# A change to a kernel

A Trainium2 kernel in Tile for eight cores. Each change is traced through the code before it is run; then its result is given, and at the end why.

## The inputs

From the reference program:

~~~python
kernel_name = 'mk_macaron_d2_jaxref_r4_25161d'
~~~

The reference program's inputs, by name, type and shape, before any split over the cores:

~~~text
L0_attn_x: bfloat16 [4, 512, 512]
L0_attn_qkv: bfloat16 [512, 1536]
L0_attn_o_proj: bfloat16 [512, 512]
L0_attn_gamma: bfloat16 [512]
L0_attn_beta: bfloat16 [512]
L0_ffn_W1: bfloat16 [2048, 512]
L0_ffn_W2: bfloat16 [512, 2048]
L0_ffn_W3: bfloat16 [2048, 512]
L1_attn_B: bfloat16 [256, 512]
L1_attn_C: bfloat16 [512, 256]
L1_attn_D: bfloat16 [512]
L1_ffn_gate_w: bfloat16 [1408, 512]
L1_ffn_up_w: bfloat16 [1408, 512]
L1_ffn_down_w: bfloat16 [512, 1408]
L1_ffn_gate_s: bfloat16 [1408]
L1_ffn_up_s: bfloat16 [1408]
L1_ffn_down_s: bfloat16 [512]
~~~

## The kernel

This version passes the check below.

~~~python
import numpy as np
import ml_dtypes
import concourse.bass as bass
from concourse import mybir
from concourse.masks import make_identity
from concourse.replica_groups import get_hbm_peer
BF = mybir.dt.bfloat16
F32 = mybir.dt.float32
ALU = mybir.AluOpType
ACT = mybir.ActivationFunctionType
AX = mybir.AxisListType
P = 128
D = 512
EPS = 1e-5
MASKED = -1e30
ALL = ("core_a", "core_b", "hbm")
GROUPS = [list(range(8))]
def input_shard_spec():
    return {
        "L0_attn_x": (("core_a", "core_b"), None, None),
        "L0_ffn_W1": (ALL, None),
        "L0_ffn_W2": (ALL, None),
        "L0_ffn_W3": (ALL, None),
        "L0_attn_o_proj": (None, "hbm"),
        "L1_attn_B": (ALL, None),
        "L1_attn_C": (ALL, None),
        "L1_ffn_gate_w": (ALL, None),
        "L1_ffn_up_w": (ALL, None),
        "L1_ffn_down_w": (ALL, None),
        "L1_ffn_gate_s": (ALL,),
        "L1_ffn_up_s": (ALL,),
        "L1_ffn_down_s": (ALL,),
    }
def _hadamard(n):
    h = np.ones((1, 1), np.float32)
    while h.shape[0] < n:
        h = np.block([[h, h], [h, -h]])
    return h
def _tables():
    had = _hadamard(P)
    had16 = np.kron(np.eye(8, dtype=np.float32), _hadamard(16))
    const = np.concatenate([had, had16], axis=1).astype(ml_dtypes.bfloat16)
    tri = np.where(np.arange(P)[None, :] <= np.arange(P)[:, None], 0.0, MASKED)
    zero = np.zeros((P, P))
    dead = np.full((P, P), MASKED)
    rows = []
    for h in range(2):
        rows.append(
            np.concatenate(
                [tri, zero if h else dead, zero, tri, zero, dead if h else zero], axis=1
            )
        )
    mask = np.concatenate(rows, axis=0).astype(ml_dtypes.bfloat16)
    return const, mask
def kernel(tc, ins, outs):
    nc = tc.nc
    out = outs[0]
    ins = {k: v[tuple(slice(None) for _ in v.shape)] for k, v in ins.items()}
    const_np, mask_np = _tables()
    const_d = nc.inline_tensor(const_np, name="k_const")
    mask_d = nc.inline_tensor(mask_np, name="k_mask")
    import contextlib
    with contextlib.ExitStack() as es:
        wp = es.enter_context(tc.sbuf_pool(name="wp", bufs=1))
        sp = es.enter_context(tc.sbuf_pool(name="sp", bufs=2))
        ps = es.enter_context(tc.psum_pool(name="ps", bufs=2))
        def psum(tag, shape, dt=F32):
            return ps.tile(shape, dt, name=f"ps_{tag}", tag=tag)
        es.enter_context(tc.manual_schedule())
        ident_t = wp.tile([P, P], BF, name="ident")
        make_identity(nc, ident_t[:])
        ident = ident_t[:]
        w1n = wp.tile([P, 2, D], BF, name="w1n", tag="w1n")
        w3n = wp.tile([P, 2, D], BF, name="w3n", tag="w3n")
        const = wp.tile([P, 2 * P], BF, name="const")
        had = const[:, 0:P]
        had16 = const[:, P : 2 * P]
        x_in = ins["L0_attn_x"]
        xb = [wp.tile([P, D], BF, name=f"xb{t}") for t in range(2)]
        nc.sync.dma_start(out=w1n[:, 0, :], in_=ins["L0_ffn_W1"][0:P, :])
        nc.scalar.dma_start(out=w3n[:, 0, :], in_=ins["L0_ffn_W3"][0:P, :])
        nc.scalar.dma_start(out=w1n[:, 1, :], in_=ins["L0_ffn_W1"][P : 2 * P, :])
        pid_sp = nc.sync.partition_id()
        h_sp, dk_sp = nc.sync.snap(pid_sp % 2), nc.sync.snap(pid_sp // 2)
        nc.sync.dma_start(out=xb[0][:], in_=x_in[0, bass.ds(h_sp * P, P), :])
        nc.sync.dma_start(out=xb[1][:], in_=x_in[0, bass.ds(384 - h_sp * P, P), :])
        nc.scalar.dma_start(out=w3n[:, 1, :], in_=ins["L0_ffn_W3"][P : 2 * P, :])
        nc.scalar.dma_start(out=const[:], in_=const_d[:, :])
        half2 = wp.tile([P, 2], F32, name="half2")
        nc.gpsimd.memset(half2[:], -0.5)
        half = half2[:, 0:1]
        srow = wp.tile([16, P], BF, name="srow")
        nc.gpsimd.memset(srow[:], 0.0)
        m13 = [wp.tile([P, 1024], BF, name=f"m13_{k}", tag=f"m13_{k}") for k in range(2)]
        W1a = wp.tile([P, 8, 4, P], BF, name="W1a")
        W3a = wp.tile([P, 8, 4, P], BF, name="W3a")
        W13 = wp.tile([P, 8, 2, 4, P], BF, name="W13")
        m2 = wp.tile([P, 16, 64], BF, name="m2")
        W2g = wp.tile([P, 8, 16, 64], BF, name="W2g")
        NI = 176
        mgu = wp.tile([P, 8, NI], BF, name="mgu")
        GU = wp.tile([P, 8, 8, NI], BF, name="GU")
        NM = 1472
        mm = wp.tile([P, NM], BF, name="mm")
        MM = wp.tile([P, 8, NM], BF, name="MM")
        kvp = [wp.tile([P, 8, P], BF, name=f"kvp{t}") for t in range(2)]
        oall = [wp.tile([P, 8, D], BF, name=f"oall{t}") for t in range(2)]
        shared = [W1a[:], W3a[:], W13[:], W2g[:], GU[:], MM[:]] + [w[:] for w in kvp + oall]
        cc = es.enter_context(tc.collective(replica_groups=GROUPS, shared_outs=shared, sems=15))
        flat = "R p f -> S p R f"
        def gather(i, dst, src, acq):
            inc = cc.remote_dma_broadcast_einops(dst, src, remote_sem=cc.sems[i], repeat=flat)
            cc.wait_inc(cc.sems[i], inc, acquire=[acq])
        qkv = ins["L0_attn_qkv"]
        wqv = wp.tile([P, 3 * D], BF, name="wqv", tag="wqv")
        wo = wp.tile([P, 4, 256], BF, name="wo")
        nc.sync.dma_start(out=srow[0:4, :], in_=ins["L0_attn_gamma"].rearrange("(k p) -> k p", p=P))
        nc.sync.dma_start(out=srow[4:8, :], in_=ins["L0_attn_beta"].rearrange("(k p) -> k p", p=P))
        nc.sync.dma_start(out=srow[12:13, 0:64], in_=ins["L1_ffn_down_s"].unsqueeze(0))
        for w, nm in enumerate(("gate", "up")):
            ss = ins[f"L1_ffn_{nm}_s"].unsqueeze(0)
            nc.sync.dma_start(out=srow[8 + 2 * w : 9 + 2 * w, :], in_=ss[:, 0:P])
            nc.sync.dma_start(out=srow[9 + 2 * w : 10 + 2 * w, 0:48], in_=ss[:, P:NI])
        w2n = wp.tile([P, 8, P], BF, name="w2n", tag="w2n")
        wk = wp.tile([P, 2, D], BF, name="wk", tag="wk")
        dnn = wp.tile([64, 1408], BF, name="dnn")
        bn_ = wp.tile([32, D], BF, name="bn_")
        cn_ = wp.tile([64, 256], BF, name="cn_")
        gun = wp.tile([P, 4, D], BF, name="gun")
        mask = wp.tile([P, 768], BF, name="mask")
        dvec = wp.tile([P, D], BF, name="dvec")
        def second_loads():
            nc.gpsimd.memset(w2n[0:1, 0:1, 0:1], 0.0)
            nc.sync.dma_start(
                out=w2n[:], in_=ins["L0_ffn_W2"].flatten().rearrange("(j p l) -> p j l", j=8, p=P)
            )
            nc.sync.dma_start(out=wqv[:], in_=qkv[bass.ds(dk_sp * P, P), :])
            nc.sync.dma_start(out=wo[:], in_=ins["L0_attn_o_proj"].rearrange("(k p) n -> p k n", p=P))
            nc.sync.dma_start(
                out=wk[:], in_=qkv[bass.ds(h_sp * 256, 256), D : 2 * D].rearrange("(k p) n -> p k n", p=P)
            )
            nc.sync.dma_start(out=dnn[:], in_=ins["L1_ffn_down_w"][:, :])
            nc.sync.dma_start(out=bn_[:], in_=ins["L1_attn_B"][:, :])
            nc.sync.dma_start(out=cn_[:], in_=ins["L1_attn_C"][:, :])
        def third_loads():
            nc.gpsimd.memset(gun[0:1, 0:1, 0:1], 0.0)
            for w, nm in enumerate(("gate", "up")):
                src = ins[f"L1_ffn_{nm}_w"]
                nc.sync.dma_start(out=gun[:, 2 * w, :], in_=src[0:P, :])
                nc.sync.dma_start(out=gun[0:48, 2 * w + 1, :], in_=src[P:NI, :])
            nc.sync.dma_start(out=mask[:], in_=mask_d[bass.ds(h_sp * P, P), :])
        def late_loads():
            nc.gpsimd.memset(dvec[0:1, 0:1], 0.0)
            nc.sync.dma_start(out=dvec[:], in_=ins["L1_attn_D"].partition_broadcast(P))
        def half_stats(st, x, h):
            nc.vector.bn_stats(out=st[:, h, :], in_=x[:, h * 256 : (h + 1) * 256])
        def new_stats(t):
            return sp.tile([P, 2, 6], F32, name=f"st{t}")
        def ln_start(st, attn=False):
            mv = sp.tile([P, 2], F32, name="mv")
            nc.vector.bn_aggr(out=mv[:], in_=st[:])
            ve = sp.tile([P, 2], F32, name="ve")
            n = 1
            if attn:
                nc.vector.tensor_scalar(
                    out=ve[:, 0:1], in0=mv[:, 1:2], scalar1=1.0 + EPS, scalar2=EPS * EPS, op0=ALU.mult, op1=ALU.add
                )
                n = 2
            nc.vector.tensor_scalar(
                out=ve[:, n - 1 : n], in0=mv[:, 1:2], scalar1=EPS, scalar2=None, op0=ALU.add
            )
            r = sp.tile([P, 2], F32, name="r")
            nc.gpsimd.tensor_tensor(out=r[:, 0:n], in0=ve[:, 0:n], in1=half2[:, 0:n], op=ALU.pow)
            return mv, r
        def normalize(x, mv, r):
            z = sp.tile([P, D], BF, name="z")
            nc.vector.tensor_scalar(
                out=z[:], in0=x, scalar1=mv[:, 0:1], scalar2=r[:, 0:1], op0=ALU.subtract, op1=ALU.mult
            )
            return z
        def transpose(z):
            pt = psum("tp", [P, 4, P], BF)
            for k in range(4):
                nc.tensor.transpose(pt[:, k, :], z[:, k * P : (k + 1) * P], ident)
            return pt
        def ln_T(x, st, t):
            yield 0, 0, 0
            mv, r = ln_start(st)
            yield 0, 2.1, 0
            z = normalize(x, mv, r)
            yield 0.3, 1.2, 0
            pt = transpose(z)
            zT = sp.tile([P, 4, P], BF, name=f"zT{t}")
            nc.vector.tensor_copy(zT[:], pt[:])
            return z, zT
        def up(zT, nchunk, lhs, t, nb=None):
            hid = wp.tile([P, 16, P], BF, name=f"hid{t}", tag=f"hid{t}")
            groups = [(c, min(4, nchunk - c)) for c in range(0, nchunk, 4)]
            order = [(i, w) for i in range(len(groups)) for w in range(2)]
            if nb:
                order[0:4] = [(0, 0), (1, 0), (0, 1), (1, 1)]
            s = {}
            lat = 0.6
            for i, w in order:
                c0, n = groups[i]
                yield n * 0.265, lat, nb[w if i < 2 else 2] if nb else 0, 1
                lat = 0
                dst = psum("gu"[w], [P, 4, P])
                for j in range(n):
                    for k in range(4):
                        nc.tensor.matmul(
                            dst[:, j, :], lhsT=lhs(c0 + j, w, k), rhs=zT[:, k, :],
                            start=k == 0, stop=k == 3,
                        )
                if w == 0:
                    s[i] = sp.tile([P, 4, P], BF, name=f"s{t}")
                    nc.scalar.activation(s[i][:, 0:n, :], dst[:, 0:n, :], ACT.Silu)
                    continue
                nc.vector.tensor_tensor(
                    out=hid[:, c0 : c0 + n, :], in0=s[i][:, 0:n, :], in1=dst[:, 0:n, :], op=ALU.mult
                )
            return hid
        def ffn(x, zT, which, stage, t, nb=None, last=False, hook=None):
            n = 16 if which == 0 else 11
            lhs, rhs = (lhs0, rhs0) if which == 0 else (lhs1, rhs1)
            hid = yield from up(zT, n, lhs, t, nb)
            y = sp.tile([P, D], BF if last else F32, name=f"x{stage}_{t}", tag=f"xl{t}" if last else f"x{t}")
            for h in range(2):
                cols = slice(h * 256, (h + 1) * 256)
                for c0 in range(0, n, 8):
                    m = min(8, n - c0)
                    yield m * 0.132, 0, nb[3] if nb else 0, 1
                    if c0 == 0:
                        acc = psum("acc", [P, 256])
                    for c in range(c0, c0 + m):
                        nc.tensor.matmul(
                            acc[:], lhsT=hid[:, c, :], rhs=rhs(c, h), start=c == 0, stop=c == n - 1
                        )
                    if hook:
                        hook(2 * h + c0 // 8)
                yield 0, 0, 0
                nc.vector.tensor_tensor(out=y[:, cols], in0=acc[:], in1=x[:, cols], op=ALU.add)
                if last:
                    yield from store(y, t, h)
                else:
                    if h == 0:
                        st = new_stats(t)
                    half_stats(st, y, h)
            return None if last else (y[:], st)
        scal = wp.tile([P, 16], F32, name="scal")
        gus = scal[:, 8:12].rearrange("p (w q) -> p w q", w=2)
        dns = scal[0:64, 12:13]
        def prep():
            for hk in range(2):
                yield 0.9, 0, 0
                pt = psum("tp", [P, 8, P], BF)
                for w, src in enumerate((w1n, w3n)):
                    for dk in range(4):
                        nc.tensor.transpose(
                            pt[:, w * 4 + dk, :], src[:, hk, dk * P : (dk + 1) * P], ident
                        )
                nc.vector.tensor_copy(m13[hk][:, 0:512], pt[:, 0:4, :].rearrange("p a b -> p (a b)"))
                nc.scalar.copy(m13[hk][:, 512:1024], pt[:, 4:8, :].rearrange("p a b -> p (a b)"))
                if hk == 0:
                    for w, wt in enumerate((W1a, W3a)):
                        gather(
                            (0, 13)[w], wt[:].rearrange("p r b c -> p r (b c)"),
                            m13[0][:, 512 * w : 512 * w + 512], wt[:],
                        )
                    second_loads()
            fqv = wp.tile([P, 8, P], BF, name="fqv")
            fk = wp.tile([P, 4, 2, P], BF, name="fk")
            yield 0, 0, T_G1
            gather(1, W13[:].rearrange("p r a b c -> p r (a b c)"), m13[1][:], W13[:])
            yield 0.8, 0, T_W2N
            t1 = wp.tile([P, 8, P], BF, name="t1", tag="t1")
            for hf in range(2):
                pt = psum("acc", [P, 4, P])
                for j in range(4):
                    nc.tensor.matmul(
                        pt[:, j, :], lhsT=w2n[:, hf * 4 + j, :], rhs=had16, start=True, stop=True
                    )
                (nc.vector.tensor_copy if hf else nc.scalar.copy)(t1[:, hf * 4 : hf * 4 + 4, :], pt[:])
            yield 0.8, 0.7, 0
            w2scale = 0.5 / float(np.sqrt(2048.0))
            for hf in range(2):
                pt = psum("acc", [P, 4, 8, 16])
                nc.tensor.matmul(
                    pt[:].rearrange("p j d c -> p (j d c)"),
                    lhsT=had,
                    rhs=t1[:, hf * 4 : hf * 4 + 4, :].rearrange("p j k -> p (j k)"),
                    start=True,
                    stop=True,
                )
                dst = m2[:, :, hf * 32 : (hf + 1) * 32].rearrange("p c (j d) -> p j d c", j=4)
                for j in range(4):
                    if j % 2:
                        nc.vector.tensor_scalar(
                            out=dst[:, j], in0=pt[:, j], scalar1=w2scale, scalar2=None, op0=ALU.mult
                        )
                    else:
                        nc.scalar.mul(dst[:, j], pt[:, j], w2scale)
            gather(2, W2g[:].rearrange("p r c d -> p r (c d)"), m2[:].rearrange("p c d -> p (c d)"), W2g[:])
            third_loads()
            yield 0.9, 0, T_WQV
            pt = psum("tp", [P, 8, P], BF)
            for j in range(4):
                nc.tensor.transpose(pt[:, j, :], wqv[:, j * P : (j + 1) * P], ident)
                nc.tensor.transpose(pt[:, 4 + j, :], wqv[:, 2 * D + j * P : 2 * D + (j + 1) * P], ident)
            nc.vector.tensor_copy(fqv[:], pt[:])
            yield 0.05, 0, T_SROW
            pt = psum("tp", [P, 16], BF)
            nc.tensor.transpose(pt[:], srow[:], ident[0:16, 0:16])
            nc.vector.tensor_copy(scal[:], pt[:])
            yield 0.8, 0, T_WK
            pt = psum("tp", [P, 4, 2, P], BF)
            for j in range(4):
                for e in range(2):
                    nc.tensor.transpose(pt[:, j, e, :], wk[:, e, j * P : (j + 1) * P], ident)
            nc.vector.tensor_copy(fk[:], pt[:])
            yield 0, 0, T_DN
            dsc = wp.tile([64, 1408], BF, name="dsc", tag="wqv")
            dview = dnn[:].rearrange("p (r i) -> p r i", r=8)
            dns2 = wp.tile([64, 1], F32, name="dns2")
            nc.vector.tensor_scalar(out=dns2[:], in0=dns, scalar1=0.5, scalar2=None, op0=ALU.mult)
            nc.vector.tensor_scalar(
                out=dsc[:, 0:1024].rearrange("p (r i) -> p r i", r=8), in0=dview[:, :, 0:P],
                scalar1=dns2[:], scalar2=None, op0=ALU.mult,
            )
            nc.vector.tensor_scalar(
                out=dsc[:, 1024:1408].rearrange("p (r i) -> p r i", r=8), in0=dview[:, :, P:NI],
                scalar1=dns2[:], scalar2=None, op0=ALU.mult,
            )
            yield 0.9, 0.7, 0
            pt = psum("acc", [P, 2, 256])
            for j in range(4):
                nc.tensor.matmul(
                    pt[:, 0, :], lhsT=fqv[:, j, :], rhs=fk[:, j].rearrange("p e n -> p (e n)"),
                    start=j == 0, stop=j == 3,
                )
            for j in range(4):
                nc.tensor.matmul(pt[:, 1, :], lhsT=fqv[:, 4 + j, :], rhs=wo[:, j, :], start=j == 0, stop=j == 3)
            nc.scalar.copy(mm[:, 960:NM], pt[:].rearrange("p a b -> p (a b)"))
            yield 0.8, 0, 0
            pt = psum("tp", [P, 11, 64], BF)
            for k in range(11):
                nc.tensor.transpose(pt[:, k, :], dsc[:, k * P : (k + 1) * P], ident[0:64, 0:64])
            nc.vector.tensor_copy(mm[:, 0:704], pt[:].rearrange("p a b -> p (a b)"))
            pt = psum("tp", [P, 256], BF)
            for k in range(4):
                nc.tensor.transpose(
                    pt[:, k * 32 : (k + 1) * 32], bn_[:, k * P : (k + 1) * P], ident[0:32, 0:32]
                )
            for k in range(2):
                nc.tensor.transpose(
                    pt[:, 128 + k * 64 : 192 + k * 64], cn_[:, k * P : (k + 1) * P], ident[0:64, 0:64]
                )
            nc.vector.tensor_copy(mm[:, 704:960], pt[:])
            gather(3, MM[:], mm[:], MM[:])
            late_loads()
            yield 0, 0, T_GU
            for w in range(2):
                for q, n in ((0, P), (1, 48)):
                    nc.vector.tensor_scalar(
                        out=gun[0:n, 2 * w + q, :], in0=gun[0:n, 2 * w + q, :],
                        scalar1=gus[0:n, w, q : q + 1], scalar2=None, op0=ALU.mult,
                    )
            yield 0, 1.0, 0
            for w in range(2):
                for q, n in ((0, P), (1, 48)):
                    yield 0.25, 0, 0
                    pt = psum("tp", [P, 4, P], BF)
                    for dk in range(4):
                        nc.tensor.transpose(
                            pt[:, dk, 0:n], gun[0:n, 2 * w + q, dk * P : (dk + 1) * P], ident[0:n, 0:n]
                        )
                    (nc.vector.tensor_copy if q else nc.scalar.copy)(
                        mgu[:, 4 * w : 4 * w + 4, q * P : q * P + n], pt[:, :, 0:n]
                    )
            while not exchanged:
                yield 0, 0.3, 0
            gather(4, GU[:].rearrange("p r k i -> p r (k i)"), mgu[:].rearrange("p k i -> p (k i)"), GU[:])
        DN = MM[:, :, 0:704].rearrange("p r (k d) -> p k r d", k=11)
        BT = MM[:, :, 704:832].rearrange("p r (k n) -> p k r n", k=4)
        CT = MM[:, :, 832:960].rearrange("p r (k d) -> p k r d", k=2)
        BTc = wp.tile([P, 4, 8, 32], BF, name="BTc", tag="wk")
        BTf = BTc[:].rearrange("p k r n -> p k (r n)")
        GT = wp.tile([P, 8, 8, 48], BF, name="GT")
        GTf = GT[:].rearrange("p k r i -> p k (r i)")
        def a_lhs(k, m):
            return MM[:, 2 * k + m // 2, 960 + (m % 2) * P : 1088 + (m % 2) * P]
        def m_rhs(k):
            return MM[:, 2 * k : 2 * k + 2, 1216:NM]
        def lhs0(c, w, k):
            if c < 8:
                return (W1a, W3a)[w][:, c, k, :]
            return W13[:, c - 8, w, k, :]
        def rhs0(c, h):
            return W2g[:, 4 * h : 4 * h + 4, 2 * (c % 8) + c // 8, :]
        def lhs1(c, w, k):
            if c < 8:
                return GU[:, c, 4 * w + k, 0:P]
            return GTf[:, 4 * w + k, (c - 8) * P : (c - 7) * P]
        def rhs1(c, h):
            return DN[:, c, 4 * h : 4 * h + 4]
        kv = [wp.tile([P, 8, P], BF, name=f"kv{t}", tag=("w2n", "t1")[t]) for t in range(2)]
        exchanged = []
        def exchange(t):
            for arm in tc.SwitchCoreId([mybir.EngineType.Pool], n=128):
                peer = get_hbm_peer(arm.pa)
                for i in range(2):
                    cols = slice(4 * i, 4 * i + 4)
                    cc.remote_dma(
                        kvp[t][:, cols], kv[t][:, cols], remote_sem=cc.sems[5 + 2 * t + i], pid=peer.peer_pid,
                        routing_id=peer.peer_routing_id, dma_engine_mask=peer.peer_dma_mask,
                    )
            for i in range(2):
                cc.wait_inc(
                    cc.sems[5 + 2 * t + i], 16, acquire=[kvp[t][:, 4 * i : 4 * i + 4]], expected_ns=2500
                )
            exchanged.append(t)
        def attn(x, st, t):
            yield 0, 0, 0
            mv, r = ln_start(st, attn=True)
            yield 0, 2.1, 0
            z = normalize(x, mv, r)
            yield 0.3, 0.75, T_MM
            pt = transpose(z)
            for k in range(4):
                if k % 2:
                    nc.scalar.activation(
                        kv[t][:, k, :], pt[:, k, :], ACT.Identity, bias=scal[:, 4 + k : 5 + k],
                        scale=scal[:, k : k + 1],
                    )
                else:
                    nc.vector.tensor_scalar(
                        out=kv[t][:, k, :], in0=pt[:, k, :], scalar1=scal[:, k : k + 1],
                        scalar2=scal[:, 4 + k : 5 + k], op0=ALU.mult, op1=ALU.add,
                    )
            yield 0.9, 0.8, 0
            pq = psum("g", [P, 4, P])
            for m in range(4):
                for k in range(4):
                    nc.tensor.matmul(
                        pq[:, m, :], lhsT=a_lhs(k, m), rhs=kv[t][:, k, :], start=k == 0, stop=k == 3
                    )
            q = sp.tile([P, 4, P], BF, name="qT")
            nc.vector.tensor_scalar(
                out=q[:], in0=pq[:], scalar1=1.0 / float(np.sqrt(512.0)), scalar2=None, op0=ALU.mult
            )
            yield 0.9, 0, 0
            pv = psum("u", [P, D])
            for k in range(4):
                nc.tensor.matmul(pv[:], lhsT=kv[t][:, k, :], rhs=m_rhs(k), start=k == 0, stop=k == 3)
            nc.scalar.copy(kv[t][:, 4:8, :].rearrange("p a b -> p (a b)"), pv[:])
            exchange(t)
            z1 = sp.tile([P, D], F32, name="z1", tag="tmpf")
            nc.vector.tensor_scalar(
                out=z1[:], in0=x, scalar1=mv[:, 0:1], scalar2=r[:, 1:2], op0=ALU.subtract, op1=ALU.mult
            )
            xz = wp.tile([P, D], F32, name=f"xz{t}", tag=("w1n", "w3n")[t])
            nc.gpsimd.tensor_tensor(out=xz[:], in0=x, in1=z1[:], op=ALU.add)
            keys = [kv[0], kvp[0]] if t == 0 else [kv[0], kv[1], kvp[0], kvp[1]]
            nk = len(keys)
            mk = mask[:, 0:256] if t == 0 else mask[:, 256:768]
            sps = psum("u", [P, 4, P])
            for i, kt in enumerate(keys):
                yield 0.27, 0, 0
                for k in range(4):
                    nc.tensor.matmul(
                        sps[:, i, :], lhsT=q[:, k, :], rhs=kt[:, k, :], start=k == 0, stop=k == 3
                    )
            yield 0, 0, 0
            sm = sp.tile([P, 4, P], F32, name="sm", tag="tmpf")
            nc.vector.tensor_tensor(
                out=sm[:, 0:nk, :], in0=sps[:, 0:nk, :],
                in1=mk.rearrange("p (a b) -> p a b", b=P), op=ALU.add,
            )
            nm = sp.tile([P, 1], F32, name="nm")
            nc.vector.reduce_max(
                out=nm[:], in_=sm[:, 0:nk, :].rearrange("p a b -> p (a b)"), axis=AX.X, negate=True
            )
            yield 0, 1.3, 0
            pr = sp.tile([P, 4, P], BF, name="pr")
            rsum = sp.tile([P, 1], F32, name="rsum")
            nc.scalar.activation(pr[:, 0:nk, :], sm[:, 0:nk, :], ACT.Exp, bias=nm[:], accum_out=rsum[:])
            yield nk * 0.07, 0.8, 0
            ppt = psum("tp", [P, 4, P], BF)
            for i in range(nk):
                nc.tensor.transpose(ppt[:, i, :], pr[:, i, :], ident)
            prT = sp.tile([P, 4, P], BF, name="prT")
            nc.vector.tensor_copy(prT[:, 0:nk, :], ppt[:, 0:nk, :])
            rinv = sp.tile([P, 1], F32, name="rinv")
            nc.vector.reciprocal(out=rinv[:], in_=rsum[:])
            y = sp.tile([P, D], F32, name=f"x2_{t}", tag=f"x{t}")
            lat = 0.6
            for h in range(2):
                cols = slice(h * 256, (h + 1) * 256)
                yield nk * 0.13, lat, 0
                lat = 0
                acc = psum("acc", [P, 256])
                for i, kt in enumerate(keys):
                    nc.tensor.matmul(
                        acc[:], lhsT=prT[:, i, :],
                        rhs=kt[:, 4 + 2 * h : 6 + 2 * h, :].rearrange("p a b -> p (a b)"),
                        start=i == 0, stop=i == nk - 1,
                    )
                yield 0, 0, 0
                nc.vector.scalar_tensor_tensor(
                    out=y[:, cols], in0=acc[:], scalar=rinv[:], in1=xz[:, cols], op0=ALU.mult, op1=ALU.add
                )
                if h == 0:
                    st = new_stats(t)
                half_stats(st, y, h)
            return y[:], st
        def ssm(x, st, t):
            z, zT = yield from ln_T(x, st, t)
            dz = sp.tile([P, D], F32, name="dz", tag="tmpf")
            nc.gpsimd.tensor_tensor(out=dz[:], in0=z[:], in1=dvec[:], op=ALU.mult)
            xd = wp.tile([P, D], F32, name="xd", tag=("w1n", "w3n")[t])
            nc.gpsimd.tensor_tensor(out=xd[:], in0=dz[:], in1=x, op=ALU.add)
            yield 0.53, 0.6, 0
            pst = psum("g", [P, 4, P])
            for m in range(2):
                for k in range(4):
                    nc.tensor.matmul(
                        pst[:, m, :], lhsT=BTf[:, k, m * P : (m + 1) * P], rhs=zT[:, k, :],
                        start=k == 0, stop=k == 3,
                    )
            stt = sp.tile([P, 2, P], BF, name="stt")
            nc.scalar.activation(stt[:], pst[:, 0:2, :], ACT.Tanh)
            y = sp.tile([P, D], F32, name=f"x5_{t}", tag=f"x{t}")
            lat = 0.5
            for h in range(2):
                cols = slice(h * 256, (h + 1) * 256)
                yield 0.27, lat, 0
                lat = 0
                acc = psum("acc", [P, 256])
                for m in range(2):
                    nc.tensor.matmul(
                        acc[:], lhsT=stt[:, m, :], rhs=CT[:, m, 4 * h : 4 * h + 4], start=m == 0, stop=m == 1
                    )
                yield 0, 0, 0
                nc.vector.tensor_tensor(out=y[:, cols], in0=acc[:], in1=xd[:, cols], op=ALU.add)
                if h == 0:
                    st = new_stats(t)
                half_stats(st, y, h)
            return y[:], st
        def store(y, t, h):
            yield 0, 0, 0
            if t == 0 and h == 0:
                return
            if t == 0:
                inc = cc.remote_dma_broadcast_einops(oall[t][:], y[:], remote_sem=cc.sems[14], repeat=flat)
                cc.wait_inc(cc.sems[14], inc, acquire=[oall[t][:]])
                parts = [(0, 512)]
            else:
                cols = slice(h * 256, (h + 1) * 256)
                dst = oall[t][:, :, cols]
                sem = cc.sems[11 + h]
                inc = cc.remote_dma_broadcast_einops(dst, y[:, cols], remote_sem=sem, repeat=flat)
                cc.wait_inc(sem, inc, acquire=[dst])
                parts = [(h * 256, 256)]
            for c, n in parts:
                for hh in range(2):
                    row = hh * P if t == 0 else 384 - hh * P
                    nc.sync.dma_start(
                        out=out[:, row : row + P, c : c + n].rearrange("b p d -> p b d"),
                        in_=oall[t][:, :, c : c + n].rearrange("p (b h) d -> p h b d", h=2)[:, hh],
                    )
        T_H, T_W2, T_MM = (17.0, 20.0, 29.1), 36.5, 46.0
        T_G1, T_W2N, T_WQV, T_WK, T_SROW, T_DN, T_GU = 16.5, 21.4, 22.6, 30.2, 24.5, 30.4, 39.0
        def regroup(i):
            if i == 0:
                nc.vector.tensor_copy(BTc[:], BT)
            for w in range(2 * i, 2 * i + 2):
                nc.vector.tensor_copy(GT[:, w], GU[:, :, w, P:NI])
        stage = [0, 0, 0]
        def stream(t):
            x = xb[t][:]
            yield 0, 0, 13.0
            st = new_stats(t)
            for h in range(2):
                half_stats(st, x, h)
            _, zT = yield from ln_T(x, st, t)
            stage[t + 1] += 1
            x, st = yield from ffn(x, zT, 0, 1, t, nb=T_H + (T_W2,))
            stage[t + 1] += 1
            x, st = yield from attn(x, st, t)
            _, zT = yield from ln_T(x, st, t)
            stage[t + 1] += 1
            x, st = yield from ffn(x, zT, 0, 3, t, hook=regroup if t == 0 else None)
            _, zT = yield from ln_T(x, st, t)
            stage[t + 1] += 1
            x, st = yield from ffn(x, zT, 1, 4, t)
            stage[t + 1] += 1
            x, st = yield from ssm(x, st, t)
            _, zT = yield from ln_T(x, st, t)
            stage[t + 1] += 1
            yield from ffn(x, zT, 1, 6, t, last=True)
        now = 11.5
        live = [[g, next(g), now, i] for i, g in enumerate((prep(), stream(0), stream(1)))]
        def ready_at(w):
            return max(w[2] + w[1][1], w[1][2])
        def rank(w):
            return len(w[1]) > 3, stage[w[3]], w[3]
        while live:
            now = max(now, min(ready_at(w) for w in live))
            w = min((w for w in live if ready_at(w) <= now), key=rank)
            now += w[1][0] * (1.6 if now < 22.0 else 1.0)
            w[2] = now
            try:
                w[1] = next(w[0])
            except StopIteration:
                live.remove(w)
~~~

## The check

Each version is built for the chip and then run in the instruction-level simulator with its race detector on. The run must end, and the outputs must be finite and agree with the reference within bounds. A version can fail by a data race, a semaphore race, a deadlock, NaN or inf, wrong values, a read of memory that it has not written, or a refusal by the build. The simulator fills memory that was never written with NaN and refuses most reads of bytes that still belong to an earlier tile. Tile gives a tile its slot at its first write; tiles of one tag take their slots in the order in which the code first writes them, while other ready work may be reordered; a deadlock over slots is found when the kernel is built. The race detector takes semaphore waits and drains, with what follows from them, as order. Queue order serves between TensorE's matmuls and transposes, except in the row-tile case below; on another engine it does not order a compute instruction's write after an earlier compute instruction's read, whatever the distance. It also counts as data races, when nothing orders them, two engines on one PSUM bank and 32-partition quadrant, reads included; two matmuls from different row tiles of one tiling mode into one bank and quadrant; and two Pool instructions in which different Q7 cores both read or both write the same 16 partitions, the cores being counted from each operand's start partition. A wait on an engine's compute instruction covers its earlier compute instructions. Most reads of SBUF or PSUM bytes last written under another tensor's name are refused, padding included.

## Change 1, to the kernel above

~~~diff
--- before.py
+++ after.py
@@ -81,6 +81,7 @@
         nc.scalar.dma_start(out=w3n[:, 0, :], in_=ins["L0_ffn_W3"][0:P, :])
         nc.scalar.dma_start(out=w1n[:, 1, :], in_=ins["L0_ffn_W1"][P : 2 * P, :])
         pid_sp = nc.sync.partition_id()
+        pid_act = nc.scalar.partition_id()
         h_sp, dk_sp = nc.sync.snap(pid_sp % 2), nc.sync.snap(pid_sp // 2)
         nc.sync.dma_start(out=xb[0][:], in_=x_in[0, bass.ds(h_sp * P, P), :])
         nc.sync.dma_start(out=xb[1][:], in_=x_in[0, bass.ds(384 - h_sp * P, P), :])
@@ -89,7 +90,7 @@
         half2 = wp.tile([P, 2], F32, name="half2")
         nc.gpsimd.memset(half2[:], -0.5)
         half = half2[:, 0:1]
-        srow = wp.tile([16, P], BF, name="srow")
+        srow = wp.tile([17, P], BF, name="srow")
         nc.gpsimd.memset(srow[:], 0.0)
         m13 = [wp.tile([P, 1024], BF, name=f"m13_{k}", tag=f"m13_{k}") for k in range(2)]
         W1a = wp.tile([P, 8, 4, P], BF, name="W1a")
@@ -100,12 +101,13 @@
         NI = 176
         mgu = wp.tile([P, 8, NI], BF, name="mgu")
         GU = wp.tile([P, 8, 8, NI], BF, name="GU")
-        NM = 1472
-        mm = wp.tile([P, NM], BF, name="mm")
-        MM = wp.tile([P, 8, NM], BF, name="MM")
+        ma = wp.tile([P, 512], BF, name="ma")
+        MA = wp.tile([P, 8, 512], BF, name="MA")
+        md = wp.tile([P, 960], BF, name="md")
+        MD = wp.tile([P, 8, 960], BF, name="MD")
         kvp = [wp.tile([P, 8, P], BF, name=f"kvp{t}") for t in range(2)]
         oall = [wp.tile([P, 8, D], BF, name=f"oall{t}") for t in range(2)]
-        shared = [W1a[:], W3a[:], W13[:], W2g[:], GU[:], MM[:]] + [w[:] for w in kvp + oall]
+        shared = [W1a[:], W3a[:], W13[:], W2g[:], GU[:], MA[:], MD[:]] + [w[:] for w in kvp + oall]
         cc = es.enter_context(tc.collective(replica_groups=GROUPS, shared_outs=shared, sems=15))
         flat = "R p f -> S p R f"
         def gather(i, dst, src, acq):
@@ -116,6 +118,7 @@
         wo = wp.tile([P, 4, 256], BF, name="wo")
         nc.sync.dma_start(out=srow[0:4, :], in_=ins["L0_attn_gamma"].rearrange("(k p) -> k p", p=P))
         nc.sync.dma_start(out=srow[4:8, :], in_=ins["L0_attn_beta"].rearrange("(k p) -> k p", p=P))
+        nc.sync.dma_start(out=srow[13:17, :], in_=ins["L1_attn_D"].rearrange("(k p) -> k p", p=P))
         nc.sync.dma_start(out=srow[12:13, 0:64], in_=ins["L1_ffn_down_s"].unsqueeze(0))
         for w, nm in enumerate(("gate", "up")):
             ss = ins[f"L1_ffn_{nm}_s"].unsqueeze(0)
@@ -128,7 +131,6 @@
         cn_ = wp.tile([64, 256], BF, name="cn_")
         gun = wp.tile([P, 4, D], BF, name="gun")
         mask = wp.tile([P, 768], BF, name="mask")
-        dvec = wp.tile([P, D], BF, name="dvec")
         def second_loads():
             nc.gpsimd.memset(w2n[0:1, 0:1, 0:1], 0.0)
             nc.sync.dma_start(
@@ -136,12 +138,6 @@
             )
             nc.sync.dma_start(out=wqv[:], in_=qkv[bass.ds(dk_sp * P, P), :])
             nc.sync.dma_start(out=wo[:], in_=ins["L0_attn_o_proj"].rearrange("(k p) n -> p k n", p=P))
-            nc.sync.dma_start(
-                out=wk[:], in_=qkv[bass.ds(h_sp * 256, 256), D : 2 * D].rearrange("(k p) n -> p k n", p=P)
-            )
-            nc.sync.dma_start(out=dnn[:], in_=ins["L1_ffn_down_w"][:, :])
-            nc.sync.dma_start(out=bn_[:], in_=ins["L1_attn_B"][:, :])
-            nc.sync.dma_start(out=cn_[:], in_=ins["L1_attn_C"][:, :])
         def third_loads():
             nc.gpsimd.memset(gun[0:1, 0:1, 0:1], 0.0)
             for w, nm in enumerate(("gate", "up")):
@@ -149,9 +145,9 @@
                 nc.sync.dma_start(out=gun[:, 2 * w, :], in_=src[0:P, :])
                 nc.sync.dma_start(out=gun[0:48, 2 * w + 1, :], in_=src[P:NI, :])
             nc.sync.dma_start(out=mask[:], in_=mask_d[bass.ds(h_sp * P, P), :])
-        def late_loads():
-            nc.gpsimd.memset(dvec[0:1, 0:1], 0.0)
-            nc.sync.dma_start(out=dvec[:], in_=ins["L1_attn_D"].partition_broadcast(P))
+            nc.sync.dma_start(out=dnn[:], in_=ins["L1_ffn_down_w"][:, :])
+            nc.sync.dma_start(out=bn_[:], in_=ins["L1_attn_B"][:, :])
+            nc.sync.dma_start(out=cn_[:], in_=ins["L1_attn_C"][:, :])
         def half_stats(st, x, h):
             nc.vector.bn_stats(out=st[:, h, :], in_=x[:, h * 256 : (h + 1) * 256])
         def new_stats(t):
@@ -191,7 +187,7 @@
             yield 0.3, 1.2, 0
             pt = transpose(z)
             zT = sp.tile([P, 4, P], BF, name=f"zT{t}")
-            nc.vector.tensor_copy(zT[:], pt[:])
+            (nc.scalar.copy if stage[t + 1] else nc.vector.tensor_copy)(zT[:], pt[:])
             return z, zT
         def up(zT, nchunk, lhs, t, nb=None):
             hid = wp.tile([P, 16, P], BF, name=f"hid{t}", tag=f"hid{t}")
@@ -225,21 +221,23 @@
             lhs, rhs = (lhs0, rhs0) if which == 0 else (lhs1, rhs1)
             hid = yield from up(zT, n, lhs, t, nb)
             y = sp.tile([P, D], BF if last else F32, name=f"x{stage}_{t}", tag=f"xl{t}" if last else f"x{t}")
-            for h in range(2):
+            acc = [None, None]
+            for c0, h in ((0, 0), (8, 0), (0, 1), (8, 1)) if which == 0 else ((0, 0), (0, 1), (8, 0), (8, 1)):
                 cols = slice(h * 256, (h + 1) * 256)
-                for c0 in range(0, n, 8):
-                    m = min(8, n - c0)
-                    yield m * 0.132, 0, nb[3] if nb else 0, 1
-                    if c0 == 0:
-                        acc = psum("acc", [P, 256])
-                    for c in range(c0, c0 + m):
-                        nc.tensor.matmul(
-                            acc[:], lhsT=hid[:, c, :], rhs=rhs(c, h), start=c == 0, stop=c == n - 1
-                        )
-                    if hook:
-                        hook(2 * h + c0 // 8)
+                m = min(8, n - c0)
+                yield m * 0.132, 0, nb[3] if nb else 0, 1
+                if c0 == 0:
+                    acc[h] = psum("acc", [P, 256])
+                for c in range(c0, c0 + m):
+                    nc.tensor.matmul(
+                        acc[h][:], lhsT=hid[:, c, :], rhs=rhs(c, h), start=c == 0, stop=c == n - 1
+                    )
+                if hook:
+                    hook(2 * h + c0 // 8)
+                if c0 == 0:
+                    continue
                 yield 0, 0, 0
-                nc.vector.tensor_tensor(out=y[:, cols], in0=acc[:], in1=x[:, cols], op=ALU.add)
+                nc.vector.tensor_tensor(out=y[:, cols], in0=acc[h][:], in1=x[:, cols], op=ALU.add)
                 if last:
                     yield from store(y, t, h)
                 else:
@@ -247,7 +245,8 @@
                         st = new_stats(t)
                     half_stats(st, y, h)
             return None if last else (y[:], st)
-        scal = wp.tile([P, 16], F32, name="scal")
+        scal = wp.tile([P, 17], F32, name="scal")
+        diag = wp.tile([P, 4, P], BF, name="diag")
         gus = scal[:, 8:12].rearrange("p (w q) -> p w q", w=2)
         dns = scal[0:64, 12:13]
         def prep():
@@ -268,6 +267,13 @@
                             m13[0][:, 512 * w : 512 * w + 512], wt[:],
                         )
                     second_loads()
+                else:
+                    nc.scalar.dma_start(
+                        out=wk[:],
+                        in_=qkv[bass.ds(nc.scalar.snap(pid_act % 2) * 256, 256), D : 2 * D].rearrange(
+                            "(k p) n -> p k n", p=P
+                        ),
+                    )
             fqv = wp.tile([P, 8, P], BF, name="fqv")
             fk = wp.tile([P, 4, 2, P], BF, name="fk")
             yield 0, 0, T_G1
@@ -301,7 +307,6 @@
                     else:
                         nc.scalar.mul(dst[:, j], pt[:, j], w2scale)
             gather(2, W2g[:].rearrange("p r c d -> p r (c d)"), m2[:].rearrange("p c d -> p (c d)"), W2g[:])
-            third_loads()
             yield 0.9, 0, T_WQV
             pt = psum("tp", [P, 8, P], BF)
             for j in range(4):
@@ -309,16 +314,52 @@
                 nc.tensor.transpose(pt[:, 4 + j, :], wqv[:, 2 * D + j * P : 2 * D + (j + 1) * P], ident)
             nc.vector.tensor_copy(fqv[:], pt[:])
             yield 0.05, 0, T_SROW
-            pt = psum("tp", [P, 16], BF)
-            nc.tensor.transpose(pt[:], srow[:], ident[0:16, 0:16])
-            nc.vector.tensor_copy(scal[:], pt[:])
+            pt = psum("tp", [P, 32], BF)
+            nc.tensor.transpose(pt[:, 0:17], srow[:], ident[0:17, 0:17])
+            nc.vector.tensor_copy(scal[:], pt[:, 0:17])
             yield 0.8, 0, T_WK
             pt = psum("tp", [P, 4, 2, P], BF)
             for j in range(4):
                 for e in range(2):
                     nc.tensor.transpose(pt[:, j, e, :], wk[:, e, j * P : (j + 1) * P], ident)
             nc.vector.tensor_copy(fk[:], pt[:])
-            yield 0, 0, T_DN
+            yield 0.9, 0.7, 0
+            pt = psum("acc", [P, 2, 256])
+            for j in range(4):
+                nc.tensor.matmul(
+                    pt[:, 0, :], lhsT=fqv[:, j, :], rhs=fk[:, j].rearrange("p e n -> p (e n)"),
+                    start=j == 0, stop=j == 3,
+                )
+            for j in range(4):
+                nc.tensor.matmul(pt[:, 1, :], lhsT=fqv[:, 4 + j, :], rhs=wo[:, j, :], start=j == 0, stop=j == 3)
+            nc.scalar.copy(ma[:], pt[:].rearrange("p a b -> p (a b)"))
+            gather(3, MA[:], ma[:], MA[:])
+            third_loads()
+            for k in range(4):
+                nc.gpsimd.tensor_scalar(
+                    out=diag[:, k, :], in0=ident, scalar1=scal[:, 13 + k : 14 + k], scalar2=None, op0=ALU.mult
+                )
+            yield 0, 0, T_GU, 1
+            for w in range(2):
+                for q, n in ((0, P), (1, 48)):
+                    nc.vector.tensor_scalar(
+                        out=gun[0:n, 2 * w + q, :], in0=gun[0:n, 2 * w + q, :],
+                        scalar1=gus[0:n, w, q : q + 1], scalar2=None, op0=ALU.mult,
+                    )
+            lat = 1.0
+            for w in range(2):
+                for q, n in ((0, P), (1, 48)):
+                    yield 0.25, lat, 0, 1
+                    lat = 0
+                    pt = psum("tp", [P, 4, P], BF)
+                    for dk in range(4):
+                        nc.tensor.transpose(
+                            pt[:, dk, 0:n], gun[0:n, 2 * w + q, dk * P : (dk + 1) * P], ident[0:n, 0:n]
+                        )
+                    (nc.vector.tensor_copy if q else nc.scalar.copy)(
+                        mgu[:, 4 * w : 4 * w + 4, q * P : q * P + n], pt[:, :, 0:n]
+                    )
+            yield 0, 0, 0, 1
             dsc = wp.tile([64, 1408], BF, name="dsc", tag="wqv")
             dview = dnn[:].rearrange("p (r i) -> p r i", r=8)
             dns2 = wp.tile([64, 1], F32, name="dns2")
@@ -331,21 +372,12 @@
                 out=dsc[:, 1024:1408].rearrange("p (r i) -> p r i", r=8), in0=dview[:, :, P:NI],
                 scalar1=dns2[:], scalar2=None, op0=ALU.mult,
             )
-            yield 0.9, 0.7, 0
-            pt = psum("acc", [P, 2, 256])
-            for j in range(4):
-                nc.tensor.matmul(
-                    pt[:, 0, :], lhsT=fqv[:, j, :], rhs=fk[:, j].rearrange("p e n -> p (e n)"),
-                    start=j == 0, stop=j == 3,
-                )
-            for j in range(4):
-                nc.tensor.matmul(pt[:, 1, :], lhsT=fqv[:, 4 + j, :], rhs=wo[:, j, :], start=j == 0, stop=j == 3)
-            nc.scalar.copy(mm[:, 960:NM], pt[:].rearrange("p a b -> p (a b)"))
-            yield 0.8, 0, 0
+            yield 0.5, 0.9, 0, 1
             pt = psum("tp", [P, 11, 64], BF)
             for k in range(11):
                 nc.tensor.transpose(pt[:, k, :], dsc[:, k * P : (k + 1) * P], ident[0:64, 0:64])
-            nc.vector.tensor_copy(mm[:, 0:704], pt[:].rearrange("p a b -> p (a b)"))
+            nc.vector.tensor_copy(md[:, 0:704], pt[:].rearrange("p a b -> p (a b)"))
+            yield 0.35, 0, 0, 1
             pt = psum("tp", [P, 256], BF)
             for k in range(4):
                 nc.tensor.transpose(
@@ -355,42 +387,22 @@
                 nc.tensor.transpose(
                     pt[:, 128 + k * 64 : 192 + k * 64], cn_[:, k * P : (k + 1) * P], ident[0:64, 0:64]
                 )
-            nc.vector.tensor_copy(mm[:, 704:960], pt[:])
-            gather(3, MM[:], mm[:], MM[:])
-            late_loads()
-            yield 0, 0, T_GU
-            for w in range(2):
-                for q, n in ((0, P), (1, 48)):
-                    nc.vector.tensor_scalar(
-                        out=gun[0:n, 2 * w + q, :], in0=gun[0:n, 2 * w + q, :],
-                        scalar1=gus[0:n, w, q : q + 1], scalar2=None, op0=ALU.mult,
-                    )
-            yield 0, 1.0, 0
-            for w in range(2):
-                for q, n in ((0, P), (1, 48)):
-                    yield 0.25, 0, 0
-                    pt = psum("tp", [P, 4, P], BF)
-                    for dk in range(4):
-                        nc.tensor.transpose(
-                            pt[:, dk, 0:n], gun[0:n, 2 * w + q, dk * P : (dk + 1) * P], ident[0:n, 0:n]
-                        )
-                    (nc.vector.tensor_copy if q else nc.scalar.copy)(
-                        mgu[:, 4 * w : 4 * w + 4, q * P : q * P + n], pt[:, :, 0:n]
-                    )
-            while not exchanged:
-                yield 0, 0.3, 0
+            nc.vector.tensor_copy(md[:, 704:960], pt[:])
+            while len(exchanged) < 2:
+                yield 0, 0.3, 0, 1
+            gather(9, MD[:], md[:], MD[:])
             gather(4, GU[:].rearrange("p r k i -> p r (k i)"), mgu[:].rearrange("p k i -> p (k i)"), GU[:])
-        DN = MM[:, :, 0:704].rearrange("p r (k d) -> p k r d", k=11)
-        BT = MM[:, :, 704:832].rearrange("p r (k n) -> p k r n", k=4)
-        CT = MM[:, :, 832:960].rearrange("p r (k d) -> p k r d", k=2)
+        DN = MD[:, :, 0:704].rearrange("p r (k d) -> p k r d", k=11)
+        BT = MD[:, :, 704:832].rearrange("p r (k n) -> p k r n", k=4)
+        CT = MD[:, :, 832:960].rearrange("p r (k d) -> p k r d", k=2)
         BTc = wp.tile([P, 4, 8, 32], BF, name="BTc", tag="wk")
         BTf = BTc[:].rearrange("p k r n -> p k (r n)")
         GT = wp.tile([P, 8, 8, 48], BF, name="GT")
         GTf = GT[:].rearrange("p k r i -> p k (r i)")
         def a_lhs(k, m):
-            return MM[:, 2 * k + m // 2, 960 + (m % 2) * P : 1088 + (m % 2) * P]
+            return MA[:, 2 * k + m // 2, (m % 2) * P : (m % 2) * P + P]
         def m_rhs(k):
-            return MM[:, 2 * k : 2 * k + 2, 1216:NM]
+            return MA[:, 2 * k : 2 * k + 2, 256:512]
         def lhs0(c, w, k):
             if c < 8:
                 return (W1a, W3a)[w][:, c, k, :]
@@ -427,16 +439,10 @@
             yield 0.3, 0.75, T_MM
             pt = transpose(z)
             for k in range(4):
-                if k % 2:
-                    nc.scalar.activation(
-                        kv[t][:, k, :], pt[:, k, :], ACT.Identity, bias=scal[:, 4 + k : 5 + k],
-                        scale=scal[:, k : k + 1],
-                    )
-                else:
-                    nc.vector.tensor_scalar(
-                        out=kv[t][:, k, :], in0=pt[:, k, :], scalar1=scal[:, k : k + 1],
-                        scalar2=scal[:, 4 + k : 5 + k], op0=ALU.mult, op1=ALU.add,
-                    )
+                nc.vector.tensor_scalar(
+                    out=kv[t][:, k, :], in0=pt[:, k, :], scalar1=scal[:, k : k + 1],
+                    scalar2=scal[:, 4 + k : 5 + k], op0=ALU.mult, op1=ALU.add,
+                )
             yield 0.9, 0.8, 0
             pq = psum("g", [P, 4, P])
             for m in range(4):
@@ -452,6 +458,8 @@
             pv = psum("u", [P, D])
             for k in range(4):
                 nc.tensor.matmul(pv[:], lhsT=kv[t][:, k, :], rhs=m_rhs(k), start=k == 0, stop=k == 3)
+            warm = sp.tile([P, 1], F32, name="warm")
+            nc.scalar.activation(warm[:], half, ACT.Exp)
             nc.scalar.copy(kv[t][:, 4:8, :].rearrange("p a b -> p (a b)"), pv[:])
             exchange(t)
             z1 = sp.tile([P, D], F32, name="z1", tag="tmpf")
@@ -464,18 +472,19 @@
             nk = len(keys)
             mk = mask[:, 0:256] if t == 0 else mask[:, 256:768]
             sps = psum("u", [P, 4, P])
+            sm = sps
             for i, kt in enumerate(keys):
                 yield 0.27, 0, 0
+                if i == 0:
+                    nc.tensor.matmul(
+                        sps[:, 0:nk, :], lhsT=ident, rhs=mk.rearrange("p (a b) -> p a b", b=P),
+                        start=True, stop=False,
+                    )
                 for k in range(4):
                     nc.tensor.matmul(
-                        sps[:, i, :], lhsT=q[:, k, :], rhs=kt[:, k, :], start=k == 0, stop=k == 3
+                        sps[:, i, :], lhsT=q[:, k, :], rhs=kt[:, k, :], start=False, stop=i == nk - 1 and k == 3
                     )
             yield 0, 0, 0
-            sm = sp.tile([P, 4, P], F32, name="sm", tag="tmpf")
-            nc.vector.tensor_tensor(
-                out=sm[:, 0:nk, :], in0=sps[:, 0:nk, :],
-                in1=mk.rearrange("p (a b) -> p a b", b=P), op=ALU.add,
-            )
             nm = sp.tile([P, 1], F32, name="nm")
             nc.vector.reduce_max(
                 out=nm[:], in_=sm[:, 0:nk, :].rearrange("p a b -> p (a b)"), axis=AX.X, negate=True
@@ -515,10 +524,6 @@
             return y[:], st
         def ssm(x, st, t):
             z, zT = yield from ln_T(x, st, t)
-            dz = sp.tile([P, D], F32, name="dz", tag="tmpf")
-            nc.gpsimd.tensor_tensor(out=dz[:], in0=z[:], in1=dvec[:], op=ALU.mult)
-            xd = wp.tile([P, D], F32, name="xd", tag=("w1n", "w3n")[t])
-            nc.gpsimd.tensor_tensor(out=xd[:], in0=dz[:], in1=x, op=ALU.add)
             yield 0.53, 0.6, 0
             pst = psum("g", [P, 4, P])
             for m in range(2):
@@ -529,19 +534,24 @@
                     )
             stt = sp.tile([P, 2, P], BF, name="stt")
             nc.scalar.activation(stt[:], pst[:, 0:2, :], ACT.Tanh)
+            pc = psum("g", [P, D])
+            for k in range(4):
+                nc.tensor.matmul(
+                    pc[:, k * P : (k + 1) * P], lhsT=zT[:, k, :], rhs=diag[:, k, :], start=True, stop=False
+                )
             y = sp.tile([P, D], F32, name=f"x5_{t}", tag=f"x{t}")
             lat = 0.5
             for h in range(2):
                 cols = slice(h * 256, (h + 1) * 256)
                 yield 0.27, lat, 0
                 lat = 0
-                acc = psum("acc", [P, 256])
+                acc = pc[:, cols]
                 for m in range(2):
                     nc.tensor.matmul(
-                        acc[:], lhsT=stt[:, m, :], rhs=CT[:, m, 4 * h : 4 * h + 4], start=m == 0, stop=m == 1
+                        acc, lhsT=stt[:, m, :], rhs=CT[:, m, 4 * h : 4 * h + 4], start=False, stop=m == 1
                     )
                 yield 0, 0, 0
-                nc.vector.tensor_tensor(out=y[:, cols], in0=acc[:], in1=xd[:, cols], op=ALU.add)
+                nc.vector.tensor_tensor(out=y[:, cols], in0=acc, in1=x[:, cols], op=ALU.add)
                 if h == 0:
                     st = new_stats(t)
                 half_stats(st, y, h)
@@ -568,14 +578,14 @@
                         out=out[:, row : row + P, c : c + n].rearrange("b p d -> p b d"),
                         in_=oall[t][:, :, c : c + n].rearrange("p (b h) d -> p h b d", h=2)[:, hh],
                     )
-        T_H, T_W2, T_MM = (17.0, 20.0, 29.1), 36.5, 46.0
-        T_G1, T_W2N, T_WQV, T_WK, T_SROW, T_DN, T_GU = 16.5, 21.4, 22.6, 30.2, 24.5, 30.4, 39.0
+        T_H, T_W2, T_MM = (17.0, 20.0, 29.6), 36.0, 39.0
+        T_G1, T_W2N, T_WQV, T_WK, T_SROW, T_GU = 16.5, 21.4, 22.6, 24.0, 24.5, 41.5
         def regroup(i):
             if i == 0:
                 nc.vector.tensor_copy(BTc[:], BT)
             for w in range(2 * i, 2 * i + 2):
                 nc.vector.tensor_copy(GT[:, w], GU[:, :, w, P:NI])
-        stage = [0, 0, 0]
+        stage = [9, 0, 0]
         def stream(t):
             x = xb[t][:]
             yield 0, 0, 13.0
@@ -589,7 +599,7 @@
             x, st = yield from attn(x, st, t)
             _, zT = yield from ln_T(x, st, t)
             stage[t + 1] += 1
-            x, st = yield from ffn(x, zT, 0, 3, t, hook=regroup if t == 0 else None)
+            x, st = yield from ffn(x, zT, 0, 3, t, hook=regroup if t == 1 else None)
             _, zT = yield from ln_T(x, st, t)
             stage[t + 1] += 1
             x, st = yield from ffn(x, zT, 1, 4, t)
~~~

### Trace

1. The hunks, in order.
   - `pid_act` is read on the scalar queue.
   - `srow` grows to 17 rows.
   - `mm/MM` become `ma/MA` (512 columns) and `md/MD` (960).
   - D is loaded into `srow[13:17]`; `dvec` and `late_loads` go.
   - `wk` moves to the scalar queue; `dnn`, `bn_`, `cn_` move to `third_loads`.
   - In `ln_T` the zT copy runs on scalar once `stage[t + 1]` is nonzero.
   - `ffn` keeps two `acc` tiles for `which == 1`.
   - `scal` is 17 wide; `diag` is new, written by Pool.
   - In `prep`, gather 3 is early; the GU and MD work is late, with 4-tuple yields, and gathers 9 and 4 follow `while len(exchanged) < 2`.
   - attn: all-vector affine, a `warm` Exp, and the mask added by a matmul.
   - ssm: `pc` in tag `g` is seeded by diag matmuls.
   - Times change; `stage = [9, 0, 0]`; the hook moves to `t == 1`.

2. `srow`: gamma 0:4, beta 4:8, gate/up 8:12, down 12, D 13:17, all over one memset. The transpose writes `pt[:, 0:17]`, an odd count of bf16. The Trainium skill says such a transpose zeroes the half-word after the last element; that is column 17 of a 32-column tile, and only `pt[:, 0:17]` is read. Harmless. `diag` reads `scal[:, 13..16]`, written by that vector copy earlier in `prep`.

3. Are semaphores reused? 0, 13, 1, 2, 3, 4, 5..8, 11, 12, 14 were used; 9 was free. Distinct.

4. `wk` is written by the scalar DMA at hk=1 and read at T_WK. `BTc` shares its tag and is first written in `regroup`, much later. `dsc` follows `wqv`, whose readers are past. Both orders hold.

5. Mask matmul: `start=True` over `sps[:, 0:nk, :]` (256 or 512 fp32, one bank at most) sets the bits, and the later `start=False` matmuls add onto it. The sum is right; the Exp reads PSUM on scalar, which is legal. `sm` no longer uses `tmpf`.

6. When are gathers 9 and 4 emitted? `rank` is `len(w[1]) > 3, stage[w[3]], w[3]`. The tail of `prep` yields 4-tuples with stage 9, so it loses to any ready stream step. The loop by hand:
   - Streams run ln, and stream 0 enters `up` at 18.76. `prep` does W2N, WQV, SROW, WK and the fqv step, ending near 28.5, then waits for 41.5.
   - Stream 0 runs its last four up steps to about 34.9 and its down steps from about 37.0 to 41.2; attn of stream 0 transposes near 44.7, exchange(0) near 47.6, and finishes near 53.0.
   - Stream 1 finishes its first ffn near 52.5. `prep` gets the gap: gun scaling near 53.0, four transposes to about 55.0, `dsc`, then the `0.5` step to about 56.4.
   - Stream 0 transposes for its second ffn at about 56.7 and is ready at 57.3. Stream 1 does q, then pv with exchange(1) near 58.5, then four key steps to about 59.6, all 3-tuples and so ahead of `prep`.

7. From 59.6: does any gap let `prep` run? Stream 0 at stage 3 has eight up steps of 1.06 and four down steps of 1.056 with `lat` 0 after the first, so it is ready without a break until about 73.9. Meanwhile stream 1 finishes attn near 65.1 and its `ln_T` near 69.7, and its `up` is ready at about 70.3. It then has a ready step from 73.9 to about 86.9. Rank (True, 3, ·) beats (True, 9, 0) at every choice. The 0.35 step of `prep`, the copy into `md[:, 704:960]` and both gathers stay unselected. Stream 0 was ready over two units before the key steps ended, and stream 1 over three before stream 0 stopped, so small slips do not open a gap.

8. What reads MD and GU then? Stream 1's ffn at stage 3 carries `hook=regroup if t == 1`. Its first down step, near 83.7, calls `regroup(0)`: `nc.vector.tensor_copy(BTc[:], BT)` reads MD, and `nc.vector.tensor_copy(GT[:, w], GU[:, :, w, P:NI])` reads GU. The only writers of MD and GU are gathers 9 and 4, later in the program on every core, since all cores trace the same loop. The copy is traced before the gathers, so no dependency can hold the copy for a write that follows it. Finding: MD and GU are read before anything writes them.

9. After that, stream 0's second kind of ffn starts near 86.9 and reads `GU[:, c, ...]` directly. `prep` first finds a gap near 106, when both streams wait. Still too late.

10. Can the two open `acc` tiles lock both slots? For `which == 1` a third first write between (0, 1) and (8, 0) would block the PE queue. Stream 0's four steps run from about 93.0 to 95.9 with stream 1 at equal stage and higher index: contiguous. Stream 1's four run near 103 to 106 while stream 0 is in `ln_T`, which opens no `acc`. In the last ffn of stream 0, stream 1 only normalizes between them. No slot cycle appears.

11. Tag `g` in ssm: `pst` then `pc`, with `pc` held over four yields. Stream 0's up step (2, 0) takes the slot freed by `pst`. No cycle.

12. The seed in `pc`: four matmuls, each `start=True`, write 128-column pieces of one 2 KiB bank. The Trainium skill's PSUM page says `first_mm` clears the bits of the whole bank in the quadrants written. After k=3 only columns 384:512 have bits set. The CT matmul with `start=False`, m=0, therefore overwrites columns 0:384, dropping the D·z term; m=1 adds. A second finding: on a chip, finite wrong values in three quarters of the ssm output, had the inputs been good.

13. Weighing. Both faults are fixed by the traced order. The `regroup` reads come before any ssm matmul and touch memory nothing has written, so they are met first; the lost seed would come after. The unwritten bytes being NaN could also surface as a NaN report, but the cause is the read. The forecast is a failure by a read of never-written memory.

Verdict before the run: it reads memory that it has not written, or goes out of bounds (chance of passing: 3 in 100).

### Result

The version read memory that it had not written, or went out of bounds.

~~~text
concourse.bass_interp.WorkerFailure: Worker process crashed during simulation: 1 (exit code 1), 2 (exit code 1), 3 (exit code 1), 4 (exit code 1), 5 (exit code 1), 6 (exit code 1), 7 (exit code 1), 8 (exit code 1)
Worker 1 raised RuntimeError: Attempt to read data for sbuf tensor MD_142 (id: 26) accessed memory that's uninitialized
(The other workers' errors are in this exception's `raised`, and on stderr.)
~~~

## Trying a fix

Steps 7 and 8 found this: worker 1's uninitialized `MD_142` is the MD that `regroup(0)` reads for BT, set off by `stage = [9, 0, 0]`. Gathers 9 and 4 must be traced first; rank 2 supplies that. Step 12's seed in `pc` is mended too.

~~~diff
--- before.py
+++ after.py
@@ -538,5 +538,5 @@
             for k in range(4):
                 nc.tensor.matmul(
-                    pc[:, k * P : (k + 1) * P], lhsT=zT[:, k, :], rhs=diag[:, k, :], start=True, stop=False
+                    pc[:, k * P : (k + 1) * P], lhsT=zT[:, k, :], rhs=diag[:, k, :], start=k == 0, stop=False
                 )
             y = sp.tile([P, D], F32, name=f"x5_{t}", tag=f"x{t}")
@@ -586,5 +586,5 @@
             for w in range(2 * i, 2 * i + 2):
                 nc.vector.tensor_copy(GT[:, w], GU[:, :, w, P:NI])
-        stage = [9, 0, 0]
+        stage = [2, 0, 0]
         def stream(t):
             x = xb[t][:]
~~~

With stage 2 the tail of `prep` still yields to both first ffns, but beats every stage 3 step, so gathers 9 and 4 should be traced near 60, far before `regroup`. Later steps shift by about 0.35, which should leave the two open `acc` tiles contiguous. In `pc` only k=0 clears the bank, so all four seeds keep their bits. The main risk is a slot cycle or a hidden race in code that the failed run never reached. Chance of passing: 80 in 100.

The patched version stopped with an error in the simulator.

~~~text
concourse.bass_interp.WorkerFailure: Worker process crashed during simulation: 1 (exit code 1), 2 (exit code 1), 3 (exit code 1), 5 (exit code 1), 6 (exit code 1), 7 (exit code 1), 8 (exit code 1)
Worker 1 raised RuntimeError: I-2176: start=False matmul into ps_g_2150 outside an open accumulation group in that PSUM bank (none started, already stopped, or the data belongs to another group): missing start=True?
(The other workers' errors are in this exception's `raised`, and on stderr.)
~~~

### A second try, on top of the first

The first fault is gone: no read of MD is reported. A second one that it hid now shows, and the seed patch fell short of it. Worker 1's I-2176 is a `start=False` matmul into `ps_g_2150`, most likely `pc`, as the other tiles of tag `g` start and stop each chunk themselves. In `pc`, k=0 opens a group over 128 columns and k=1 to 3 write columns that no start covered. Later h=0, m=1 carries `stop=m == 1`, yet h=1, m=0 goes on with `start=False`. The text does not say which one I-2176 is. A repair has to give each half its own group, opened by a matmul over all its columns and stopped once. The 256-wide CT matmul can open it, with the two `diag` matmuls added afterwards, as `sps` does with its mask.

~~~diff
--- before.py
+++ after.py
@@ -535,9 +535,4 @@
             stt = sp.tile([P, 2, P], BF, name="stt")
             nc.scalar.activation(stt[:], pst[:, 0:2, :], ACT.Tanh)
-            pc = psum("g", [P, D])
-            for k in range(4):
-                nc.tensor.matmul(
-                    pc[:, k * P : (k + 1) * P], lhsT=zT[:, k, :], rhs=diag[:, k, :], start=k == 0, stop=False
-                )
             y = sp.tile([P, D], F32, name=f"x5_{t}", tag=f"x{t}")
             lat = 0.5
@@ -546,8 +541,15 @@
                 yield 0.27, lat, 0
                 lat = 0
+                if h == 0:
+                    pc = psum("g", [P, D])
                 acc = pc[:, cols]
                 for m in range(2):
                     nc.tensor.matmul(
-                        acc, lhsT=stt[:, m, :], rhs=CT[:, m, 4 * h : 4 * h + 4], start=False, stop=m == 1
+                        acc, lhsT=stt[:, m, :], rhs=CT[:, m, 4 * h : 4 * h + 4], start=m == 0, stop=False
+                    )
+                for k in range(2 * h, 2 * h + 2):
+                    nc.tensor.matmul(
+                        pc[:, k * P : (k + 1) * P], lhsT=zT[:, k, :], rhs=diag[:, k, :],
+                        start=False, stop=k == 2 * h + 1,
                     )
                 yield 0, 0, 0
~~~

Each half now opens with a 256-column start, adds m=1 and two `diag` products, and stops once. The start of h=1 clears the bank's bits but not the data, and the add of h=0 is traced before it. The sum is unchanged, and `pc` takes one `g` slot as before. What remains is a fault in the last ffn or the stores, which no run of this version has reached. Chance of passing: 86 in 100.

The patched version passed the check.

The pass confirms both orders together; neither hunk was tested alone, and the patched version was not run on a chip. It cures both faults. The `diag` matmuls are now traced after the CT matmuls of their half, and the tail of `prep` no longer ranks behind stage 3. "beats every stage 3 step" holds for 4-tuples alone. "columns that no start covered" is false: k=0 cleared the whole bank's bits. So "has to" asks too much: on a chip one start at k=0 already gives the right sum.

## Why change 1 failed

`tc.manual_schedule()` keeps the traced order, and `cc.wait_inc(..., acquire=[acq])` binds later reads and writes of that buffer, not earlier ones, so a copy traced before its gather has no write to wait for. A chip would be harmed: the copy would take whatever bytes SBUF held. In the passing kernel, 3-tuple yields and an early `gather(3, MM[:], mm[:], MM[:])` protected it.

The second fault is in the bits of `pc`. By the Trainium skill's PSUM page a start clears them over the whole bank in the quadrants it writes, so no start in that bank and those quadrants may fall between a product and a later one that is to be added to it. The simulator also wants a group that no stop has closed. With one start at k=0, the stop at h=0, m=1 most likely closed it before h=1. On a chip the stop flag has no effect, so that refusal alone marks no wrong sum there.

The trace in hindsight. Steps 6 to 8 decided it. The clock values in steps 6 to 10 were hand estimates, of which no run shows any. Replayed by the printed loop, the `0.5` step of step 6 ends near 56.6, not 56.4, because stream 1's attn transposes run before it; the times from there to step 8 move by about a quarter of a unit, and the order stays the same. Step 10's finding for the two open `acc` tiles is borne out: a deadlock over slots is found when the kernel is built, and the version of change 1 was built and reached the simulator; the patched version, which keeps them at slightly shifted times, built and ran to its end. Step 12's fault stands by the PSUM page's rule as the step gives it, but its wrong values were never run: the read came first, and the first try already changed the seed. The patched version has one start per half, on the CT matmul that comes before both of its `diag` matmuls.

To carry over. When a hand-written trace-time scheduler gives a producer a lower rank, replay its choices up to the first consumer: under a manual schedule a gather traced after its reader gives that reader nothing to wait for.
